# A change to a kernel

A Trainium2 kernel in raw Bass. Each change is traced through the code before it is run; then its result is given, and at the end why.

## The inputs

From the reference program:

~~~python
kernel_name = 'mk_adj_preln_d1_adj_r2_d87f23'
_drawn_inputs = setup_inputs
def setup_inputs(seed: int=0):
    np.random.seed(seed)
    _w = jnp.asarray
    def _rec_inputs():
        import jax
        import jax.numpy as jnp
        _gk = jax.random.key(seed)
        x = -0.0002928 + 1 * jax.random.normal(jax.random.fold_in(_gk, 1), (4096, 512), jnp.float32)
        _a = jax.random.bernoulli(jax.random.fold_in(_gk, 2), 0.000976562, (4096, 4096))
        _a = jnp.logical_or(_a, jnp.swapaxes(_a, -1, -2))
        _a = jnp.logical_or(_a, jnp.eye(4096, dtype=bool))
        _af = _a.astype(jnp.float32)
        adj = _af
        return (x, adj)
    x, adj = _rec_inputs()
    def _L0_gnn_setup():
        import jax, jax.numpy as jnp
        import numpy as np
        import math
        SENT_DIM = 512
        N_SENT = 2048
        key = jax.random.key(seed)
        ks = jax.random.split(key, 8)
        D = SENT_DIM
        s = 1.0 / math.sqrt(D)
        return {'sent_embed': jax.random.normal(ks[0], (N_SENT, D), dtype=jnp.float32), 'adj_tensor': jax.random.randint(ks[1], (N_SENT, N_SENT), 0, 2).astype(jnp.float32), 'W_q': jax.random.uniform(ks[2], (D, D), jnp.float32, -s, s), 'b_q': jax.random.uniform(ks[3], (D,), jnp.float32, -s, s), 'W_k': jax.random.uniform(ks[4], (D, D), jnp.float32, -s, s), 'b_k': jax.random.uniform(ks[5], (D,), jnp.float32, -s, s), 'W_v': jax.random.uniform(ks[6], (D, D), jnp.float32, -s, s), 'b_v': jax.random.uniform(ks[7], (D,), jnp.float32, -s, s)}
    _L0_gnn_all = _L0_gnn_setup()
    _L0_gnn_in = {k: v for k, v in _L0_gnn_all.items() if k in ('W_q', 'b_q', 'W_k', 'b_k', 'W_v', 'b_v')}
    del _L0_gnn_all
    return {'x': x, 'adj': adj, 'L0_gnn_W_q': _L0_gnn_in['W_q'], 'L0_gnn_b_q': _L0_gnn_in['b_q'], 'L0_gnn_W_k': _L0_gnn_in['W_k'], 'L0_gnn_b_k': _L0_gnn_in['b_k'], 'L0_gnn_W_v': _L0_gnn_in['W_v'], 'L0_gnn_b_v': _L0_gnn_in['b_v']}
def setup_inputs(seed=0):
    import zlib
    import numpy as np
    out = dict(_drawn_inputs(seed))
    spreads = {}
    factors = {'L0_gnn_W_q': 5.579,
     'L0_gnn_b_q': 8.0,
     'L0_gnn_W_k': 5.623,
     'L0_gnn_b_k': 8.0,
     'L0_gnn_b_v': 3.31}
    for name, (base, spread) in spreads.items():
        noise = np.random.default_rng([zlib.crc32(name.encode()), seed]).standard_normal(out[name].shape)
        drawn = base * np.exp(spread * noise) if base else spread * noise
        out[name] = jnp.asarray(drawn.astype(out[name].dtype))
    for name, factor in factors.items():
        out[name] = (out[name] * factor).astype(out[name].dtype)
    return out
~~~

## The kernel

This version passes the check below. Parts that the changes do not touch are left out, as marked.

~~~python
from contextlib import ExitStack
import concourse.bass as bass
from concourse import mybir
F32 = mybir.dt.float32
F16 = mybir.dt.float16
I32 = mybir.dt.int32
ALU = mybir.AluOpType
ACT = mybir.ActivationFunctionType
AX_X = mybir.AxisListType.X
ABSMAX = bass.bass_isa.ReduceOp.absmax
P = 128
NODES = 4096
DIM = 512
KC = DIM // P
TILES = NODES // P
CHUNK = 512
CHUNKS = NODES // CHUNK
BLOCKS = CHUNK // P
QUARTERS = 4
GROUP = 4
GROUPS = TILES // GROUP
EPS = 1e-5
SCALE = 1.0 / DIM ** 0.5
MASKED = -10000.0
# ... lines 25 to 29 left out
def adj_preln_attention(nc, x, adj, wq, bq, wk, bk, wv, bv, out):
    ctx = ExitStack()
    with ctx:
        def sb(name, shape, dt):
            return ctx.enter_context(nc.sbuf_tensor(name, shape, dt))
# ... lines 35 to 40 left out
        rows = sb("rows", [P, TILES, DIM], F32)
        v_pair = rows[:, :, :].bitcast(F16)
        ring = [sb(f"ring{u}", [P, NODES], F32) for u in range(2)]
        m_hi = sb("m_hi", [P, KC, DIM], F16)
        m_lo = sb("m_lo", [P, KC, DIM], F16)
# ... lines 46 to 51 left out
        t_rows = sb("t_rows", [P, DIM], F32)
        u_all = sb("u_all", [P, DIM], F32)
        x_again = [sb(f"x_again{u}", [P, DIM], F32) for u in range(2)]
        o_rows = [sb(f"o_rows{u}", [P, DIM], F32) for u in range(2)]
        ident = sb("ident", [P, P], F32)
        s_all = sb("s_all", [P, TILES], F32)
        s_tile = [sb(f"s_tile{u}", [P, 1], F32) for u in range(2)]
# ... lines 59 to 69 stand in the diff
        gain = sb("gain", [P, 1], F32)
        neg_gain = sb("neg_gain", [P, 1], F32)
        gain_inv = sb("gain_inv", [P, 1], F32)
        masked_at = sb("masked_at", [P, 1], F32)
        out_gain = sb("out_gain", [P, 1], F32)
        bq_bk = sb("bq_bk", [P, 1], F32)
        b_cols = sb("b_cols", [P, 2, KC], F32)
# ... lines 77 to 118 stand in the diff
        stored = [sem("stored_a"), sem("stored_b")]
        class At:
            def __init__(self, half, u):
                self.half, self.u, self.n = half, u, half * 2 + u
            def back(self, k=1):
                d = self.u - k
# ... lines 125 to 130 stand in the diff
                eng.wait_ge(s, value)
        def wide(ap3, n):
            if known(n):
# ... lines 134 to 139 left out
        def tile_of(ap3, n, a, b):
            if known(n):
                return ap3[:, n, a:b]
            return ap3[:, bass.ds(n, 1), a:b].rearrange("p o d -> p (o d)")
        block = ctx.enter_context(nc.Block())
        @block.sync
        def _(sp):
            sp.dma_start(wv_sb, wv.rearrange("(k p) n -> p k n", p=P)).then_inc(S["wv_loaded"], 16)
            sp.dma_start(bv_all[:, :], bv.rearrange("(o n) -> o n", o=1).partition_broadcast(P)
                         .rearrange("p o n -> p (o n)")).then_inc(S["bv_loaded"], 16)
            for j, b in enumerate((bq, bk)):
                sp.dma_start(b_cols[:, j, :], b.rearrange("(k p) -> p k", p=P),
                             allow_slow_non_contiguous=True).then_inc(S["bias_loaded"], 16)
            sp.dma_start(wq_sb, wq.rearrange("(k p) n -> p k n", p=P)).then_inc(S["wqk_loaded"], 16)
# ... lines 154 to 174 stand in the diff
                row, row_back, row_next = start(at.n - 2), start(at.n - 1), start(at.n + 1)
                for q in range(QUARTERS):
                    if has_next:
                        if prev:
                            after(sp, "p_ready", CHUNKS * at.back().n + 2 * q + 2)
# ... lines 180 to 192 stand in the diff
            step(At(1, 1))
            with sp.Fori(2, TILES // 2 - 1) as i:
                step(At(i, 0))
                step(At(i, 1))
            last = TILES // 2 - 1
# ... lines 198 to 201 left out
            for u in range(2):
                sp.wait_ge(stored[u], 16 * (TILES // 2))
        @block.gpsimd
        def _(pool):
            nc.gpsimd.memset(ident[:, :], 0.0).then_inc(S["ident_zero"], 1)
            nc.gpsimd.memset(zeros[:, :], 0.0).then_inc(S["zeros_ready"], 1)
            pool.wait_ge(S["ident_zero"], 1)
            nc.gpsimd.affine_select(out=ident[:, :], in_=ident[:, :], compare_op=ALU.not_equal, fill=1.0,
                                    base=0, pattern=[[-1, P]], channel_multiplier=1
                                    ).then_inc(S["ident_ready"], 1)
            for k in range(2):
# ... lines 213 to 234 stand in the diff
            pe.wait_ge(S["wv_loaded"], 16)
            for k in range(KC):
                for e in range(KC):
# ... lines 238 to 284 stand in the diff
                                       start=(k == 0 and j == 0), stop=(k == KC - 1 and j == 2))
                mm.then_inc(S["t_ready"], 1)
            def transpose_t(at):
                after(pe, "t_copied", at.n + 1)
                after(pe, "tT_lo_ready", at.n)
                for k in range(KC):
                    mm = pe.transpose(tT_bank[:, k, :], t_rows[:, k * P:(k + 1) * P], ident[:, :])
                mm.then_inc(S["tT_ready"], 1)
            def scores(at, c):
# ... lines 294 to 297 left out
                for k in range(KC):
                    for j, (a, b) in enumerate(((tT_hi, hT_hi), (tT_hi, hT_lo), (tT_lo, hT_hi))):
                        mm = pe.matmul(z_bank[c % 2][:, :], a[at.u][:, k, :], b[:, k, span],
                                       start=(k == 0 and j == 0), stop=(k == KC - 1 and j == 2))
                mm.then_inc(S["z_ready"], 1)
            def transpose_p(at, c):
                after(pe, "p_ready", CHUNKS * at.n + c + 1)
                after(pe, "pT_lo_ready", CHUNKS * at.n + c - 1)
                for b in range(BLOCKS):
                    mm = pe.transpose(pT_bank[c % 2][:, b, :], probs[c % 2][:, b * P:(b + 1) * P], ident[:, :])
# ... lines 308 to 314 stand in the diff
                    for s, (a, off) in enumerate(((pT_hi, 0), (pT_hi, DIM), (pT_lo, 0))):
                        mm = pe.matmul(o_bank[at.u][:, :], a[c % 2][:, b, :], v_pair[:, j, off:off + DIM],
                                       start=(c == 0 and b == 0 and s == 0),
                                       stop=(c == CHUNKS - 1 and b == BLOCKS - 1 and s == 2))
                mm.then_inc(S["pv_done"], 1)
            def step(at, own=True, prev=True, older=True, fold=True):
                for c in range(CHUNKS):
                    if own:
                        scores(at, c)
                    if prev:
                        transpose_p(at.back(), c)
                    if c == 0 and older:
                        weigh_v(at.back(2), CHUNKS - 1)
                    if c > 0 and prev:
                        weigh_v(at.back(), c - 1)
                    if c == 2 and fold:
# ... lines 331 to 342 stand in the diff
            with pe.Fori(1, TILES // 2 - 1) as i:
                step(At(i, 0))
                step(At(i, 1))
            last = TILES // 2 - 1
            step(At(last, 0))
            step(At(last, 1), fold=False)
            step(At(last + 1, 0), own=False, fold=False)
            weigh_v(At(last, 1), CHUNKS - 1)
        @block.scalar
# ... lines 352 to 388 stand in the diff
            def exp(at, c):
                if c == 0:
                    after(act, "max_ready", at.n + 1)
                after(act, "pT_ready", CHUNKS * at.n + c - 1)
                nc.scalar.activation(probs[c % 2][:, :], ring[at.u][:, c * CHUNK:(c + 1) * CHUNK], ACT.Exp,
                                     bias=neg_max[at.u][:, 0:1], scale=gain[:, 0:1],
                                     accum_out=sums[at.u][:, c:c + 1]).then_inc(S["p_ready"], 1)
            def high_p(at, c):
                after(act, "pT_ready", CHUNKS * at.n + c + 1)
# ... lines 398 to 433 stand in the diff
            seq = [0]
            def link(ins):
                seq[0] += 1
                ins.then_inc(S["scale_seq"], 1)
                dve.wait_ge(S["scale_seq"], seq[0])
            def flat(ap3):
                return ap3.rearrange("p k n -> p (k n)")
            def magnitude(k):
                after(dve, "mag_reduced", k + 1)
                link(v.tensor_reduce(top[k][:, :], mag_all[k][:, :], AX_X, ALU.max))
                link(v.tensor_scalar(top[k][:, :], top[k][:, :], TINY, None, ALU.max))
                link(v.tensor_scalar(up_inv[k][:, :].bitcast(I32), top[k][:, :].bitcast(I32), EXPONENT, None,
                                     ALU.bitwise_and))
# ... lines 447 to 452 stand in the diff
                for k in range(KC):
# ... lines 454 to 572 stand in the diff
                after(dve, "tT_hi_ready", at.n + 1)
                v.tensor_tensor(tT_lo[at.u][:, :, :], tT_bank[:, :, :], tT_hi[at.u][:, :, :], ALU.subtract
                                ).then_inc(S["tT_lo_ready"], 1)
            def mask(at, c):
# ... lines 577 to 583 left out
                v.scalar_tensor_tensor(out=part, in0=z_bank[c % 2][:, :], scalar=s_tile[at.u][:, 0:1], in1=part,
                                       op0=ALU.add, op1=ALU.mult).then_inc(S["scored"], 1)
# ... lines 586 to 596 left out
            def finish_max(at):
                after(dve, "masked", CHUNKS * at.n + CHUNKS)
                v.tensor_scalar(neg_max[at.u][:, :], run_max[at.u][:, CHUNKS - 1:CHUNKS], neg_gain[:, 0:1], None,
                                ALU.mult).then_inc(S["max_ready"], 1)
# ... lines 601 to 605 left out
            def row_gain(at):
                after(dve, "p_ready", CHUNKS * at.n + CHUNKS)
                v.tensor_reduce(row_sum[:, :], sums[at.u][:, :], AX_X, ALU.add).then_inc(S["sum_ready"], 1)
                after(dve, "sum_ready", at.n + 1)
                v.reciprocal(row_inv[:, :], row_sum[:, :]).then_inc(S["inv_ready"], 1)
# ... lines 611 to 641 stand in the diff
    import concourse.bacc as _bacc
    from concourse import mybir as _mybir
# ... lines 644 to 654 left out
~~~

## The check

Each version is built for the chip and then run in the instruction-level simulator with its race detector on. The run must end, and the outputs must be finite and agree with the reference within bounds. A version can fail by a data race, a semaphore race, a deadlock, NaN or inf, wrong values, a read of memory that it has not written, or a refusal by the build. The simulator fills memory that was never written with NaN and refuses most reads of bytes that still belong to an earlier tile. The race detector takes semaphore waits and drains, with what follows from them, as order. Queue order serves between TensorE's matmuls and transposes, except in the row-tile case below; on another engine it does not order a compute instruction's write after an earlier compute instruction's read, whatever the distance. It also counts as data races, when nothing orders them, two engines on one PSUM bank and 32-partition quadrant, reads included; two matmuls from different row tiles of one tiling mode into one bank and quadrant; and two Pool instructions in which different Q7 cores both read or both write the same 16 partitions, the cores being counted from each operand's start partition. A wait on an engine's compute instruction covers its earlier compute instructions. Most reads of SBUF or PSUM bytes last written under another tensor's name are refused, padding included.

## Change 1, to the kernel above

~~~diff
--- before.py
+++ after.py
@@ -59,11 +59,14 @@
         run_max = [sb(f"run_max{u}", [P, CHUNKS], F32) for u in range(2)]
         neg_max = [sb(f"neg_max{u}", [P, 1], F32) for u in range(2)]
         sums = [sb(f"sums{u}", [P, CHUNKS], F32) for u in range(2)]
+        bv_all = sb("bv_all", [P, DIM], F32)
         row_sum = sb("row_sum", [P, 1], F32)
         row_inv = sb("row_inv", [P, 1], F32)
         row_out = [sb(f"row_out{u}", [P, 1], F32) for u in range(2)]
-        mag = [sb(f"mag{k}", [P, 4], F32) for k in range(2)]
-        mag_all = [sb(f"mag_all{k}", [P, 4], F32) for k in range(2)]
+        mag_v = sb("mag_v", [P, KC], F32)
+        mag_m = sb("mag_m", [P, KC + 1], F32)
+        mag = [mag_v, mag_m]
+        mag_all = [sb("mag_all_v", [P, KC], F32), sb("mag_all_m", [P, KC + 1], F32)]
         top = [sb(f"top{k}", [P, 1], F32) for k in range(2)]
         up = [sb(f"up{k}", [P, 1], F32) for k in range(2)]
         up_inv = [sb(f"up_inv{k}", [P, 1], F32) for k in range(2)]
@@ -77,42 +80,45 @@
         zeros = sb("zeros", [P, P], F32)
         stats = sb("stats", [P, GROUP, 6], F32)
         mean_var = sb("mean_var", [P, GROUP, 2], F32)
-        var_eps = sb("var_eps", [P, GROUP], F32)
-        std = sb("std", [P, GROUP], F32)
-        rstd = sb("rstd", [P, GROUP], F32)
+        mean = sb("mean", [P, TILES], F32)
+        var_eps = sb("var_eps", [P, TILES], F32)
+        root = sb("root", [P, TILES], F32)
+        rstd = sb("rstd", [P, TILES], F32)
         newton = sb("newton", [P, GROUP], F32)
-        wq_sb = ring[1][:, 0:KC * DIM].rearrange("p (k n) -> p k n", k=KC)
-        wk_sb = ring[1][:, KC * DIM:2 * KC * DIM].rearrange("p (k n) -> p k n", k=KC)
-        m_f32 = ring[0][:, 0:KC * DIM].rearrange("p (k n) -> p k n", k=KC)
-        wv_sb = ring[0][:, KC * DIM:2 * KC * DIM].rearrange("p (k n) -> p k n", k=KC)
-        wvT_hi = sb("wvT_hi", [P, KC, DIM], F16)
+        half = KC * DIM
+        wv_sb = ring[0][:, 0:half].rearrange("p (k n) -> p k n", k=KC)
+        wk_sb = ring[0][:, half:2 * half].rearrange("p (k n) -> p k n", k=KC)
+        wq_sb = ring[1][:, 0:half].rearrange("p (k n) -> p k n", k=KC)
+        wvT = ring[1][:, half:2 * half].bitcast(F16).rearrange("p (s k n) -> p s k n", s=2, k=KC)
+        wvT_hi, wvT_lo = wvT[:, 0], wvT[:, 1]
+        m_f32 = rows[:, TILES - GROUP:TILES, :]
         w_all = penalty[0]
         dot_waste = penalty[1]
-        bv_all = t_rows
-        b_wide = x_again[0][:, :].rearrange("p (k n) -> p k n", k=KC)
-        bk_wide = x_again[1][:, :].rearrange("p (k n) -> p k n", k=KC)
+        b_wide, bk_wide = (x_again[u][:, :].rearrange("p (k n) -> p k n", k=KC) for u in range(2))
+        normal = x_again
         v_f32 = o_rows
-        wvT_lo = sb("wvT_lo", [P, KC, DIM], F16)
         z_bank = [pb(f"z{u}", [P, CHUNK]) for u in range(2)]
         pT_bank = [pb(f"pT{u}", [P, BLOCKS, P]) for u in range(2)]
         o_bank = [pb(f"o{u}", [P, DIM]) for u in range(2)]
         t_bank = pb("t", [P, DIM])
         tT_bank = pb("tT", [P, KC, P])
-        m_bank = [z_bank[0], z_bank[1], o_bank[0], o_bank[1]]
-        wvT_bank = [pT_bank[0], pT_bank[1], t_bank[:, :].rearrange("p (k n) -> p k n", k=KC), tT_bank]
+        wvT_bank = [pT_bank[0][:, :, :], pT_bank[1][:, :, :],
+                    t_bank[:, :].rearrange("p (k n) -> p k n", k=KC), tT_bank[:, :, :]]
+        m_bank = [b.rearrange("p k n -> p (k n)") for b in wvT_bank]
         hT_bank = pT_bank
         v_bank = z_bank
         names = """wv_loaded wqk_loaded bias_loaded bv_loaded x_loaded x_back_a x_back_b
-            ident_zero ident_ready zeros_ready credits
+            ident_zero ident_ready zeros_ready
             wvT_ready wide_ready m_ready bias_products_ready
             m_copied u_copied w_copied bqbk_copied mag_ready mag_reduced scale_seq scales_ready
-            wvT_scaled_hi wvT_scaled_lo m_scaled_hi m_scaled_lo bv_scaled u_scaled
-            stats_seq var_ready std_ready normed hT_ready hT_hi_ready hT_lo_ready dots_done
-            v_ready v_summed v_hi_ready v_lo_ready s_all_ready
+            wvT_scaled_hi wvT_scaled_lo m_scaled_hi m_scaled_lo u_scaled
+            stats_ready aggregated var_ready root_ready inv_root newton_seq rstd_ready
+            normed hT_ready hT_hi_ready hT_lo_ready dots_done
+            v_ready v_copied v_lo_ready s_all_ready
             t_ready t_copied tT_ready tT_hi_ready tT_lo_ready s_tile_ready
             z_ready scored penalised masked max_ready
             p_ready pT_ready pT_hi_ready pT_lo_ready o_ready pv_done
-            sum_ready inv_ready row_out_ready relu_done added""".split()
+            sum_ready inv_ready row_out_ready o_scaled finished""".split()
         S = {n: sem(n) for n in names}
         adj_loaded = [[sem(f"adj_loaded{u}{q}") for q in range(QUARTERS)] for u in range(2)]
         x_back = [S["x_back_a"], S["x_back_b"]]
@@ -125,6 +131,8 @@
                 return At(self.half + d // 2, d % 2)
         def known(v):
             return isinstance(v, int)
+        def tile_in(g, j):
+            return At(g * (GROUP // 2) + j // 2, j % 2)
         def after(eng, name, value):
             s = S[name] if isinstance(name, str) else name
             if not known(value) or value > 0:
@@ -154,21 +162,21 @@
             sp.dma_start(wk_sb, wk.rearrange("(k p) n -> p k n", p=P)).then_inc(S["wqk_loaded"], 16)
             x_groups = x.rearrange("(g t p) d -> g p t d", t=GROUP, p=P)
             sp.dma_start(rows[:, 0:GROUP, :], x_groups[0]).then_inc(S["x_loaded"], 16)
-            with sp.Fori(1, GROUPS) as g:
+            with sp.Fori(1, GROUPS - 1) as g:
                 first = sp.snap(g * GROUP)
                 sp.wait_ge(S["x_loaded"], 16 * g)
                 sp.dma_start(rows[:, bass.ds(first, GROUP), :],
                              x_groups[bass.ds(g, 1)].rearrange("o p t d -> (o p) t d")
                              ).then_inc(S["x_loaded"], 16)
+            sp.wait_ge(S["x_loaded"], 16 * (GROUPS - 1))
+            after(sp, "m_scaled_lo", KC)
+            sp.dma_start(rows[:, TILES - GROUP:TILES, :], x_groups[GROUPS - 1]).then_inc(S["x_loaded"], 16)
             def start(n):
                 return n * P if known(n) else sp.snap(n * P)
             def load_adj(at, row, q):
                 w = NODES // QUARTERS
                 sp.dma_start(ring[at.u][:, q * w:(q + 1) * w],
                              adj[bass.ds(row, P), q * w:(q + 1) * w]).then_inc(adj_loaded[at.u][q], 16)
-            after(sp, "m_scaled_lo", 1)
-            after(sp, "m_scaled_hi", 1)
-            after(sp, "wvT_ready", KC)
             for q in range(QUARTERS):
                 load_adj(At(0, 0), 0, q)
             def step(at, has_next=True, stores=True, prev=True, reload=True):
@@ -180,13 +188,14 @@
                         load_adj(at.back(-1), row_next, q)
                     if q == 1 and stores:
                         done = at.back(2)
-                        after(sp, "added", done.n + 1)
+                        after(sp, "finished", done.n + 1)
                         sp.dma_start(out[bass.ds(row, P), :], o_rows[done.u][:, :]).then_inc(stored[done.u], 16)
                     if q == 2 and reload:
                         m = at.back()
-                        after(sp, "added", m.n - 1)
+                        after(sp, "finished", m.n - 1)
                         sp.dma_start(x_again[m.u][:, :], x[bass.ds(row_back, P), :]).then_inc(x_back[m.u], 16)
-            after(sp, "bias_products_ready", 1)
+            after(sp, "v_ready", TILES)
+            after(sp, "dots_done", TILES)
             step(At(0, 0), prev=False, stores=False, reload=False)
             step(At(0, 1), stores=False)
             step(At(1, 0))
@@ -213,22 +222,14 @@
                 after(pool, "mag_ready", k + 1)
                 nc.gpsimd.partition_all_reduce(mag_all[k][:, :], mag[k][:, :], P, ABSMAX
                                                ).then_inc(S["mag_reduced"], 1)
-            def v_low(at):
-                after(pool, "v_hi_ready", at.n + 1)
+            def low_v(at):
+                after(pool, "v_copied", at.n + 1)
                 nc.gpsimd.tensor_tensor(tile_of(v_pair, at.n, DIM, 2 * DIM), v_f32[at.u][:, :],
                                         tile_of(v_pair, at.n, 0, DIM), ALU.subtract
                                         ).then_inc(S["v_lo_ready"], 1)
             with pool.Fori(0, TILES // 2) as i:
-                v_low(At(i, 0))
-                v_low(At(i, 1))
-            def add_x(at):
-                after(pool, "relu_done", at.n + 1)
-                after(pool, x_back[at.u], 16 * at.half + 16)
-                nc.gpsimd.tensor_tensor(o_rows[at.u][:, :], o_rows[at.u][:, :], x_again[at.u][:, :],
-                                        ALU.add).then_inc(S["added"], 1)
-            with pool.Fori(0, TILES // 2) as i:
-                add_x(At(i, 0))
-                add_x(At(i, 1))
+                low_v(At(i, 0))
+                low_v(At(i, 1))
         @block.tensor
         def _(pe):
             pe.wait_ge(S["ident_ready"], 1)
@@ -238,47 +239,39 @@
                     mm = pe.transpose(wvT_bank[k][:, e, :], wv_sb[:, e, k * P:(k + 1) * P], ident[:, :])
                 mm.then_inc(S["wvT_ready"], 1)
             pe.wait_ge(S["wqk_loaded"], 32)
+            pe.wait_ge(S["wide_ready"], 2 * KC)
+            for dst, lhs, rhs in ((o_bank[0], b_wide, wk_sb), (o_bank[1], bk_wide, wq_sb)):
+                for e in range(KC):
+                    pe.matmul(dst[:, :], lhs[:, e, :], rhs[:, e, :], start=(e == 0), stop=(e == KC - 1))
+            for e in range(KC):
+                mm = pe.matmul(z_bank[0][:, 0:1], bk_wide[:, e, :], b_cols[:, 0, e:e + 1],
+                               start=(e == 0), stop=(e == KC - 1))
+            mm.then_inc(S["bias_products_ready"], 1)
             for d in range(KC):
+                after(pe, "wvT_scaled_lo", d + 1)
                 for e in range(KC):
-                    mm = pe.matmul(m_bank[d][:, :], wq_sb[:, e, d * P:(d + 1) * P], wk_sb[:, e, :],
+                    mm = pe.matmul(m_bank[d], wq_sb[:, e, d * P:(d + 1) * P], wk_sb[:, e, :],
                                    start=(e == 0), stop=(e == KC - 1))
                 mm.then_inc(S["m_ready"], 1)
-            pe.wait_ge(S["wide_ready"], 8)
-            after(pe, "wvT_scaled_lo", KC)
-            after(pe, "wvT_scaled_hi", KC)
-            for dst, lhs, rhs in ((wvT_bank[2], b_wide, wk_sb), (wvT_bank[3], bk_wide, wq_sb)):
-                for e in range(KC):
-                    pe.matmul(dst.rearrange("p k n -> p (k n)") if dst is wvT_bank[2] else
-                              dst[:, :, :].rearrange("p k n -> p (k n)"), lhs[:, e, :], rhs[:, e, :],
-                              start=(e == 0), stop=(e == KC - 1))
-            for e in range(KC):
-                mm = pe.matmul(pT_bank[0][:, 0, 0:1], bk_wide[:, e, :], b_cols[:, 0, e:e + 1],
-                               start=(e == 0), stop=(e == KC - 1))
-            mm.then_inc(S["bias_products_ready"], 1)
             def transpose_h(at):
                 after(pe, "normed", at.n + 1)
+                if known(at.n):
+                    after(pe, "m_copied", min(at.n + 1, 2))
                 after(pe, "hT_lo_ready", at.n - 1)
                 for k in range(KC):
-                    mm = pe.transpose(hT_bank[at.u][:, k, :], tile_of(rows, at.n, k * P, (k + 1) * P),
+                    mm = pe.transpose(hT_bank[at.u][:, k, :], normal[at.u][:, k * P:(k + 1) * P],
                                       ident[:, :])
                 mm.then_inc(S["hT_ready"], 1)
             def project_v(at):
                 after(pe, "hT_lo_ready", at.n + 1)
-                after(pe, "v_summed", at.n - 1)
+                after(pe, "v_copied", at.n - 1)
                 for k in range(KC):
                     for j, (a, b) in enumerate(((hT_hi, wvT_hi), (hT_hi, wvT_lo), (hT_lo, wvT_hi))):
                         mm = pe.matmul(v_bank[at.u][:, :], cols(a, k, at.n), b[:, k, :],
                                        start=(k == 0 and j == 0), stop=(k == KC - 1 and j == 2))
                 mm.then_inc(S["v_ready"], 1)
-            after(pe, "bqbk_copied", 1)
-            after(pe, "m_copied", KC)
-            for n in range(TILES):
-                transpose_h(At(n // 2, n % 2))
-                if n:
-                    project_v(At((n - 1) // 2, (n - 1) % 2))
-            project_v(At(TILES // 2 - 1, 1))
             def fold_t(at):
-                after(pe, "tT_hi_ready", at.n)
+                after(pe, "t_copied", at.n)
                 for k in range(KC):
                     for j, (a, b) in enumerate(((hT_hi, m_hi), (hT_hi, m_lo), (hT_lo, m_hi))):
                         mm = pe.matmul(t_bank[:, :], cols(a, k, at.n), b[:, k, :],
@@ -308,7 +301,7 @@
                 mm.then_inc(S["pT_ready"], 1)
             def weigh_v(at, c):
                 if c == 0:
-                    after(pe, "relu_done", at.n - 1)
+                    after(pe, "o_scaled", at.n - 1)
                 after(pe, "pT_lo_ready", CHUNKS * at.n + c + 1)
                 for b in range(BLOCKS):
                     j = c * BLOCKS + b
@@ -331,12 +324,23 @@
                         fold_t(at.back(-1))
                     if c == 3 and fold:
                         transpose_t(at.back(-1))
-            after(pe, "w_copied", 1)
-            after(pe, "u_copied", 1)
-            after(pe, "m_scaled_lo", 1)
-            after(pe, "m_scaled_hi", 1)
-            fold_t(At(0, 0))
-            transpose_t(At(0, 0))
+            def group(g, fold=False):
+                for j in range(GROUP):
+                    at = tile_in(g, j)
+                    transpose_h(at)
+                    if not (known(at.n) and at.n == 0):
+                        project_v(at.back())
+                    if fold and j == 0:
+                        fold_t(At(0, 0))
+                    if fold and j == 1:
+                        transpose_t(At(0, 0))
+            after(pe, "bqbk_copied", 1)
+            group(0)
+            with pe.Fori(1, GROUPS - 1) as g:
+                group(g)
+            after(pe, "m_scaled_lo", KC)
+            group(GROUPS - 1, fold=True)
+            project_v(tile_in(GROUPS - 1, GROUP - 1))
             after(pe, "v_lo_ready", TILES)
             step(At(0, 0), prev=False, older=False)
             step(At(0, 1), older=False)
@@ -352,37 +356,45 @@
         def _(act):
             def flat(ap3):
                 return ap3.rearrange("p k n -> p (k n)")
+            after(act, "scales_ready", 1)
+            for k in range(KC):
+                after(act, "wvT_ready", k + 1)
+                nc.scalar.activation(wvT_hi[:, k, :], flat(wvT_bank[k]), ACT.Copy, scale=up[0][:, 0:1]
+                                     ).then_inc(S["wvT_scaled_hi"], 1)
+            def square_root(g):
+                after(act, "var_ready", g + 1)
+                span = slice(g * GROUP, (g + 1) * GROUP) if known(g) else bass.ds(g * GROUP, GROUP)
+                nc.scalar.activation(root[:, span], var_eps[:, span], ACT.Sqrt).then_inc(S["root_ready"], 1)
+            square_root(0)
+            square_root(1)
             for d in range(KC):
                 after(act, "m_ready", d + 1)
-                nc.scalar.copy(m_f32[:, d, :], m_bank[d][:, :]).then_inc(S["m_copied"], 1)
-            after(act, "scales_ready", 1)
-            for k in range(KC):
-                b = wvT_bank[k] if k == 2 else wvT_bank[k][:, :, :]
-                nc.scalar.activation(wvT_hi[:, k, :], flat(b), ACT.Copy, scale=up[0][:, 0:1]
-                                     ).then_inc(S["wvT_scaled_hi"], 1)
-            def root(g):
-                after(act, "var_ready", g + 1)
-                nc.scalar.activation(std[:, :], var_eps[:, :], ACT.Sqrt).then_inc(S["std_ready"], 1)
+                nc.scalar.copy(m_f32[:, d, :], m_bank[d]).then_inc(S["m_copied"], 1)
             def high_h(at):
                 after(act, "hT_ready", at.n + 1)
                 nc.scalar.activation(wide(hT_hi, at.n), hT_bank[at.u][:, :, :], ACT.Relu
                                      ).then_inc(S["hT_hi_ready"], 1)
-            def high_v(at):
-                after(act, "v_summed", at.n + 1)
-                nc.scalar.copy(tile_of(v_pair, at.n, 0, DIM), v_f32[at.u][:, :]).then_inc(S["v_hi_ready"], 1)
-            for n in range(TILES):
-                if n % GROUP == 0 and n == 0:
-                    root(0)
-                high_h(At(n // 2, n % 2))
-                if n == 0:
-                    after(act, "scales_ready", 2)
-                    nc.scalar.activation(flat(m_hi[:, :, :]), flat(m_f32), ACT.Copy, scale=up[1][:, 0:1]
-                                         ).then_inc(S["m_scaled_hi"], 1)
-                if n:
-                    high_v(At((n - 1) // 2, (n - 1) % 2))
-                if n % GROUP == GROUP - 2 and n // GROUP + 1 < GROUPS:
-                    root(n // GROUP + 1)
-            high_v(At(TILES // 2 - 1, 1))
+            def copy_v(at):
+                after(act, "v_ready", at.n + 1)
+                nc.scalar.copy(tile_of(v_pair, at.n, 0, DIM), v_bank[at.u][:, :])
+                after(act, "v_lo_ready", at.n - 1)
+                nc.scalar.copy(v_f32[at.u][:, :], v_bank[at.u][:, :]).then_inc(S["v_copied"], 1)
+            def high_m(k):
+                after(act, "scales_ready", 2)
+                nc.scalar.activation(m_hi[:, k, :], m_f32[:, k, :], ACT.Copy, scale=up[1][:, 0:1]
+                                     ).then_inc(S["m_scaled_hi"], 1)
+            def group(g, roots=True, own_m=False, own_t=False):
+                for j in range(GROUP):
+                    at = tile_in(g, j)
+                    high_h(at)
+                    if not (known(at.n) and at.n == 0):
+                        copy_v(at.back())
+                    if own_m:
+                        high_m(j)
+                    if j == 0 and roots:
+                        square_root(g + 1)
+                    if own_t and j == 2:
+                        high_t(At(0, 0))
             def high_t(at):
                 after(act, "tT_ready", at.n + 1)
                 nc.scalar.copy(tT_hi[at.u][:, :, :], tT_bank[:, :, :]).then_inc(S["tT_hi_ready"], 1)
@@ -398,36 +410,27 @@
                 after(act, "pv_done", CHUNKS * at.n + c - 1)
                 nc.scalar.mul(pT_hi[c % 2][:, :, :], pT_bank[c % 2][:, :, :], P_SCALE
                               ).then_inc(S["pT_hi_ready"], 1)
-            def relu_out(at):
-                after(act, "pv_done", CHUNKS * at.n + CHUNKS)
-                after(act, "row_out_ready", at.n + 1)
-                after(act, stored[at.u], 16 * at.half)
-                nc.scalar.activation(o_rows[at.u][:, :], o_bank[at.u][:, :], ACT.Relu,
-                                     scale=row_out[at.u][:, 0:1]).then_inc(S["relu_done"], 1)
-            def step(at, prev=True, older=True, fold=True):
+            def step(at, prev=True, fold=True):
                 for c in range(CHUNKS):
                     if c == 4 and fold:
                         high_t(at.back(-1))
                     if prev:
                         exp(at.back(), c)
-                    if c == 1 and older:
-                        relu_out(at.back(2))
-                    if prev:
                         high_p(at.back(), c)
-            high_t(At(0, 0))
-            after(act, "v_lo_ready", TILES)
-            step(At(0, 0), prev=False, older=False)
-            step(At(0, 1), older=False)
-            step(At(1, 0))
-            step(At(1, 1))
-            with act.Fori(2, TILES // 2 - 1) as i:
+            group(0, roots=False, own_m=True)
+            with act.Fori(1, GROUPS - 1) as g:
+                group(g)
+            group(GROUPS - 1, roots=False, own_t=True)
+            copy_v(tile_in(GROUPS - 1, GROUP - 1))
+            step(At(0, 0), prev=False)
+            step(At(0, 1))
+            with act.Fori(1, TILES // 2 - 1) as i:
                 step(At(i, 0))
                 step(At(i, 1))
             last = TILES // 2 - 1
             step(At(last, 0))
             step(At(last, 1), fold=False)
             step(At(last + 1, 0), fold=False)
-            relu_out(At(last, 1))
         @block.vector
         def _(dve):
             v = nc.vector
@@ -447,6 +450,37 @@
                 link(v.tensor_scalar(up_inv[k][:, :], up_inv[k][:, :], 1.0 / HEADROOM, None, ALU.mult))
                 v.reciprocal(up[k][:, :], up_inv[k][:, :]).then_inc(S["scales_ready"], 1)
                 after(dve, "scales_ready", k + 1)
+            def row_stats(n, j):
+                v.bn_stats(stats[:, j, :], tile_of(rows, n, 0, DIM)).then_inc(S["stats_ready"], 1)
+            def aggregate(j):
+                v.bn_aggr(mean_var[:, j, :], stats[:, j, :]).then_inc(S["aggregated"], 1)
+            def group_span(g):
+                return slice(g * GROUP, (g + 1) * GROUP) if known(g) else bass.ds(g * GROUP, GROUP)
+            def group_var(g):
+                after(dve, "aggregated", GROUP * g + GROUP)
+                v.tensor_copy(mean[:, group_span(g)], mean_var[:, :, 0])
+                v.tensor_scalar(var_eps[:, group_span(g)], mean_var[:, :, 1], EPS, None, ALU.add
+                                ).then_inc(S["var_ready"], 1)
+            def group_rstd(g):
+                r, span = rstd[:, group_span(g)], group_span(g)
+                after(dve, "root_ready", g + 1)
+                v.reciprocal(r, root[:, span]).then_inc(S["inv_root"], 1)
+                after(dve, "inv_root", g + 1)
+                v.tensor_tensor(newton[:, :], r, r, ALU.mult).then_inc(S["newton_seq"], 1)
+                after(dve, "newton_seq", 2 * g + 1)
+                v.scalar_tensor_tensor(out=newton[:, :], in0=newton[:, :], scalar=-0.5, in1=var_eps[:, span],
+                                       op0=ALU.mult, op1=ALU.mult).then_inc(S["newton_seq"], 1)
+                after(dve, "newton_seq", 2 * g + 2)
+                v.scalar_tensor_tensor(out=r, in0=newton[:, :], scalar=1.5, in1=r,
+                                       op0=ALU.add, op1=ALU.mult).then_inc(S["rstd_ready"], 1)
+            def normalise(at):
+                n = slice(at.n, at.n + 1) if known(at.n) else bass.ds(at.n, 1)
+                after(dve, "hT_ready", at.n - 1)
+                after(dve, "dots_done", at.n - 1)
+                v.tensor_scalar(normal[at.u][:, :], tile_of(rows, at.n, 0, DIM), mean[:, n], rstd[:, n],
+                                ALU.subtract, ALU.mult).then_inc(S["normed"], 1)
+            def largest(dst, src):
+                return v.tensor_reduce(dst, src, AX_X, ALU.max, apply_absolute_value=True)
             dve.wait_ge(S["zeros_ready"], 1)
             dve.wait_ge(S["bias_loaded"], 32)
             for j, w in enumerate((b_wide, bk_wide)):
@@ -454,119 +488,95 @@
                     v.tensor_scalar(w[:, k, :], zeros[:, :], b_cols[:, j, k:k + 1], None, ALU.add
                                     ).then_inc(S["wide_ready"], 1)
             dve.wait_ge(S["wv_loaded"], 16)
-            dve.wait_ge(S["bv_loaded"], 16)
-            v.tensor_reduce(mag[0][:, 0:1], flat(wv_sb), AX_X, ALU.max)
-            v.tensor_reduce(mag[0][:, 1:2], flat(wv_sb), AX_X, ALU.min)
-            v.tensor_reduce(mag[0][:, 2:3], bv_all[:, :], AX_X, ALU.max)
-            link(v.tensor_reduce(mag[0][:, 3:4], bv_all[:, :], AX_X, ALU.min))
-            v.tensor_scalar(mag[0][:, 2:4], mag[0][:, 2:4], 1.0 / DIM, None, ALU.mult
-                            ).then_inc(S["mag_ready"], 1)
+            for k in range(KC):
+                last = largest(mag_v[:, k:k + 1], wv_sb[:, k, :])
+            last.then_inc(S["mag_ready"], 1)
             magnitude(0)
-            v.tensor_scalar(bv_all[:, :], bv_all[:, :], up[0][:, 0:1], None, ALU.mult
-                            ).then_inc(S["bv_scaled"], 1)
             v.tensor_scalar(out_gain[:, :], up_inv[0][:, :], 1.0 / P_SCALE, None, ALU.mult)
             for k in range(KC):
                 after(dve, "wvT_scaled_hi", k + 1)
-                b = wvT_bank[k] if k == 2 else wvT_bank[k][:, :, :]
-                v.scalar_tensor_tensor(out=wvT_lo[:, k, :], in0=flat(b), scalar=up[0][:, 0:1],
+                v.scalar_tensor_tensor(out=wvT_lo[:, k, :], in0=flat(wvT_bank[k]), scalar=up[0][:, 0:1],
                                        in1=wvT_hi[:, k, :], op0=ALU.mult, op1=ALU.subtract
                                        ).then_inc(S["wvT_scaled_lo"], 1)
-            dve.wait_ge(S["bias_products_ready"], 1)
-            v.tensor_copy(w_all[:, :], flat(tT_bank[:, :, :])).then_inc(S["w_copied"], 1)
-            v.tensor_copy(bq_bk[:, :], pT_bank[0][:, 0, 0:1]).then_inc(S["bqbk_copied"], 1)
-            v.tensor_copy(u_all[:, :], t_bank[:, :]).then_inc(S["u_copied"], 1)
-            dve.wait_ge(S["u_copied"], 1)
-            after(dve, "m_copied", KC)
-            v.tensor_reduce(mag[1][:, 0:1], flat(m_f32), AX_X, ALU.max)
-            v.tensor_reduce(mag[1][:, 1:2], flat(m_f32), AX_X, ALU.min)
-            v.tensor_reduce(mag[1][:, 2:3], u_all[:, :], AX_X, ALU.max)
-            link(v.tensor_reduce(mag[1][:, 3:4], u_all[:, :], AX_X, ALU.min))
-            v.tensor_scalar(mag[1][:, 2:4], mag[1][:, 2:4], 1.0 / DIM, None, ALU.mult
-                            ).then_inc(S["mag_ready"], 1)
-            STATS = 6
-            def row_stats(g):
+            for g in range(2):
                 after(dve, "x_loaded", 16 * g + 16)
                 for j in range(GROUP):
-                    ins = v.bn_stats(stats[:, j, :], tile_of(rows, g * GROUP + j, 0, DIM))
-                ins.then_inc(S["stats_seq"], 1)
-                after(dve, "stats_seq", STATS * g + 1)
-                for j in range(GROUP):
-                    ins = v.bn_aggr(mean_var[:, j, :], stats[:, j, :])
-                ins.then_inc(S["stats_seq"], 1)
-                after(dve, "stats_seq", STATS * g + 2)
-                v.tensor_scalar(var_eps[:, :], mean_var[:, :, 1], EPS, None, ALU.add
-                                ).then_inc(S["var_ready"], 1)
-            def row_rstd(g):
-                after(dve, "std_ready", g + 1)
-                v.reciprocal(rstd[:, :], std[:, :]).then_inc(S["stats_seq"], 1)
-                after(dve, "stats_seq", STATS * g + 3)
-                v.tensor_tensor(newton[:, :], rstd[:, :], rstd[:, :], ALU.mult).then_inc(S["stats_seq"], 1)
-                after(dve, "stats_seq", STATS * g + 4)
-                v.scalar_tensor_tensor(out=newton[:, :], in0=newton[:, :], scalar=-0.5, in1=var_eps[:, :],
-                                       op0=ALU.mult, op1=ALU.mult).then_inc(S["stats_seq"], 1)
-                after(dve, "stats_seq", STATS * g + 5)
-                v.scalar_tensor_tensor(out=rstd[:, :], in0=newton[:, :], scalar=1.5, in1=rstd[:, :],
-                                       op0=ALU.add, op1=ALU.mult).then_inc(S["stats_seq"], 1)
-                after(dve, "stats_seq", STATS * g + 6)
-            def normalise(g):
-                for j in range(GROUP):
-                    r = tile_of(rows, g * GROUP + j, 0, DIM)
-                    v.tensor_scalar(r, r, mean_var[:, j, 0:1], rstd[:, j:j + 1], ALU.subtract, ALU.mult
-                                    ).then_inc(S["normed"], 1)
+                    row_stats(GROUP * g + j, j)
+                    after(dve, "stats_ready", GROUP * g + j + 1)
+                    aggregate(j)
+                group_var(g)
+            group_rstd(0)
+            group_rstd(1)
+            dve.wait_ge(S["bias_products_ready"], 1)
+            after(dve, "rstd_ready", 1)
+            normalise(At(0, 0))
+            v.tensor_copy(w_all[:, :], o_bank[1][:, :]).then_inc(S["w_copied"], 1)
+            v.tensor_copy(bq_bk[:, :], z_bank[0][:, 0:1]).then_inc(S["bqbk_copied"], 1)
+            v.tensor_copy(u_all[:, :], o_bank[0][:, :]).then_inc(S["u_copied"], 1)
+            dve.wait_ge(S["u_copied"], 1)
+            largest(mag_m[:, KC:KC + 1], u_all[:, :])
+            for k in range(KC):
+                after(dve, "m_copied", k + 1)
+                last = largest(mag_m[:, k:k + 1], m_f32[:, k, :])
+            link(last)
+            v.tensor_scalar(mag_m[:, KC:KC + 1], mag_m[:, KC:KC + 1], 1.0 / DIM, None, ALU.mult
+                            ).then_inc(S["mag_ready"], 1)
+            magnitude(1)
+            link(v.tensor_scalar(gain[:, :], up_inv[1][:, :], SCALE, None, ALU.mult))
+            v.tensor_scalar(neg_gain[:, :], gain[:, :], -1.0, None, ALU.mult)
+            link(v.reciprocal(gain_inv[:, :], gain[:, :]))
+            v.tensor_scalar(masked_at[:, :], gain_inv[:, :], MASKED, None, ALU.mult)
+            v.tensor_scalar(u_all[:, :], u_all[:, :], up[1][:, 0:1], None, ALU.mult
+                            ).then_inc(S["u_scaled"], 1)
             def row_dot(at):
                 after(dve, "normed", at.n + 1)
-                v.scalar_tensor_tensor(out=dot_waste[:, :], in0=tile_of(rows, at.n, 0, DIM), scalar=0.0,
+                after(dve, "dots_done", at.n)
+                at_n = slice(at.n, at.n + 1) if known(at.n) else bass.ds(at.n, 1)
+                v.scalar_tensor_tensor(out=dot_waste[:, :], in0=normal[at.u][:, :], scalar=0.0,
                                        in1=w_all[:, :], op0=ALU.max, op1=ALU.mult,
-                                       accum_out=s_all[:, at.n:at.n + 1]).then_inc(S["dots_done"], 1)
+                                       accum_out=s_all[:, at_n]).then_inc(S["dots_done"], 1)
             def low_h(at):
                 after(dve, "hT_hi_ready", at.n + 1)
                 v.scalar_tensor_tensor(out=wide(hT_lo, at.n), in0=hT_bank[at.u][:, :, :], scalar=0.0,
                                        in1=wide(hT_hi, at.n), op0=ALU.max, op1=ALU.subtract
                                        ).then_inc(S["hT_lo_ready"], 1)
-            def sum_v(at):
-                after(dve, "v_ready", at.n + 1)
-                after(dve, "v_lo_ready", at.n - 1)
-                v.tensor_tensor(v_f32[at.u][:, :], v_bank[at.u][:, :], bv_all[:, :], ALU.add
-                                ).then_inc(S["v_summed"], 1)
-            dve.wait_ge(S["bv_scaled"], 1)
-            dve.wait_ge(S["w_copied"], 1)
-            row_stats(0)
-            row_rstd(0)
-            for n in range(TILES):
-                g = n // GROUP
-                if n % GROUP == 0:
-                    normalise(g)
-                low_h(At(n // 2, n % 2))
-                row_dot(At(n // 2, n % 2))
-                if n:
-                    sum_v(At((n - 1) // 2, (n - 1) % 2))
-                if n % GROUP == GROUP - 2 and g + 1 < GROUPS:
-                    row_stats(g + 1)
-                if n % GROUP == GROUP - 1 and g + 1 < GROUPS:
-                    row_rstd(g + 1)
-                if n == 0:
-                    magnitude(1)
-                    link(v.tensor_scalar(gain[:, :], up_inv[1][:, :], SCALE, None, ALU.mult))
-                    v.tensor_scalar(neg_gain[:, :], gain[:, :], -1.0, None, ALU.mult)
-                    link(v.reciprocal(gain_inv[:, :], gain[:, :]))
-                    v.tensor_scalar(masked_at[:, :], gain_inv[:, :], MASKED, None, ALU.mult)
-                    v.tensor_scalar(u_all[:, :], u_all[:, :], up[1][:, 0:1], None, ALU.mult
-                                    ).then_inc(S["u_scaled"], 1)
-                if n == 1:
-                    after(dve, "m_scaled_hi", 1)
-                    v.scalar_tensor_tensor(out=flat(m_lo[:, :, :]), in0=flat(m_f32), scalar=up[1][:, 0:1],
-                                           in1=flat(m_hi[:, :, :]), op0=ALU.mult, op1=ALU.subtract
-                                           ).then_inc(S["m_scaled_lo"], 1)
-            sum_v(At(TILES // 2 - 1, 1))
-            after(dve, "dots_done", TILES)
-            v.tensor_scalar(s_all[:, :], s_all[:, :], bq_bk[:, 0:1], up[1][:, 0:1], ALU.add, ALU.mult
-                            ).then_inc(S["s_all_ready"], 1)
-            dve.wait_ge(S["s_all_ready"], 1)
-            dve.wait_ge(S["u_scaled"], 1)
+            def low_m(k):
+                after(dve, "m_scaled_hi", k + 1)
+                v.scalar_tensor_tensor(out=m_lo[:, k, :], in0=m_f32[:, k, :], scalar=up[1][:, 0:1],
+                                       in1=m_hi[:, k, :], op0=ALU.mult, op1=ALU.subtract
+                                       ).then_inc(S["m_scaled_lo"], 1)
+            def group(g, stats_too=True, roots=True, own_m=False, own_t=False, more=True):
+                for j in range(GROUP):
+                    at = tile_in(g, j)
+                    if stats_too:
+                        if j == 0:
+                            after(dve, "x_loaded", 16 * g + 48)
+                        row_stats(at.n + 2 * GROUP, j)
+                    low_h(at)
+                    if j < GROUP - 1 or more:
+                        if j == GROUP - 1:
+                            after(dve, "rstd_ready", g + 2)
+                        if stats_too:
+                            after(dve, "stats_ready", at.n + 2 * GROUP + 1)
+                        normalise(at.back(-1))
+                    if stats_too:
+                        aggregate(j)
+                    row_dot(at)
+                    if j == 1 and roots:
+                        group_rstd(g + 1)
+                    if own_m:
+                        low_m(j)
+                    if own_t and j == 1:
+                        copy_t(At(0, 0))
+                    if own_t and j == 2:
+                        low_t(At(0, 0))
+                if stats_too:
+                    group_var(g + 2)
             def copy_t(at):
                 after(dve, "t_ready", at.n + 1)
                 after(dve, "tT_ready", at.n)
                 v.tensor_tensor(t_rows[:, :], t_bank[:, :], u_all[:, :], ALU.add).then_inc(S["t_copied"], 1)
+            def copy_s(at):
                 col = s_all[:, at.n:at.n + 1] if known(at.n) else s_all[:, bass.ds(at.n, 1)]
                 v.tensor_copy(s_tile[at.u][:, :], col).then_inc(S["s_tile_ready"], 1)
             def low_t(at):
@@ -611,31 +621,61 @@
                 after(dve, "inv_ready", at.n + 1)
                 v.tensor_tensor(row_out[at.u][:, :], row_inv[:, :], out_gain[:, :], ALU.mult
                                 ).then_inc(S["row_out_ready"], 1)
-            def step(at, own=True, prev=True, fold=True):
+            def finish(at):
+                after(dve, stored[at.u], 16 * at.half)
+                after(dve, "row_out_ready", at.n + 1)
+                after(dve, "pv_done", CHUNKS * at.n + CHUNKS)
+                v.scalar_tensor_tensor(out=o_rows[at.u][:, :], in0=o_bank[at.u][:, :],
+                                       scalar=row_out[at.u][:, 0:1], in1=bv_all[:, :],
+                                       op0=ALU.mult, op1=ALU.add).then_inc(S["o_scaled"], 1)
+                after(dve, x_back[at.u], 16 * at.half + 16)
+                after(dve, "o_scaled", at.n + 1)
+                v.scalar_tensor_tensor(out=o_rows[at.u][:, :], in0=o_rows[at.u][:, :], scalar=0.0,
+                                       in1=x_again[at.u][:, :], op0=ALU.max, op1=ALU.add
+                                       ).then_inc(S["finished"], 1)
+            def step(at, own=True, prev=True, fold=True, older=True):
                 for c in range(CHUNKS):
                     if c == 3 and fold:
                         copy_t(at.back(-1))
+                        copy_s(at.back(-1))
                     if own:
                         mask(at, c)
                         if c == CHUNKS - 1:
                             finish_max(at)
                     if prev:
                         low_p(at.back(), c)
+                    if c == 1 and older:
+                        finish(at.back(2))
                     if c == 4 and fold:
                         low_t(at.back(-1))
                 if prev:
                     row_gain(at.back())
-            copy_t(At(0, 0))
-            low_t(At(0, 0))
-            step(At(0, 0), prev=False)
-            step(At(0, 1))
-            with dve.Fori(1, TILES // 2 - 1) as i:
+            dve.wait_ge(S["w_copied"], 1)
+            dve.wait_ge(S["u_scaled"], 1)
+            group(0, roots=False, own_m=True)
+            with dve.Fori(1, GROUPS - 2) as g:
+                group(g)
+            group(GROUPS - 2, stats_too=False)
+            group(GROUPS - 1, stats_too=False, roots=False, own_t=True, more=False)
+            after(dve, "dots_done", TILES)
+            v.tensor_scalar(s_all[:, :], s_all[:, :], bq_bk[:, 0:1], up[1][:, 0:1], ALU.add, ALU.mult
+                            ).then_inc(S["s_all_ready"], 1)
+            dve.wait_ge(S["s_all_ready"], 1)
+            copy_s(At(0, 0))
+            dve.wait_ge(S["bv_loaded"], 16)
+            after(dve, "v_lo_ready", TILES)
+            step(At(0, 0), prev=False, older=False)
+            step(At(0, 1), older=False)
+            step(At(1, 0))
+            step(At(1, 1))
+            with dve.Fori(2, TILES // 2 - 1) as i:
                 step(At(i, 0))
                 step(At(i, 1))
             last = TILES // 2 - 1
             step(At(last, 0))
             step(At(last, 1), fold=False)
             step(At(last + 1, 0), own=False, fold=False)
+            finish(At(last, 1))
 _INS = ["x", "adj", "L0_gnn_W_q", "L0_gnn_b_q", "L0_gnn_W_k", "L0_gnn_b_k", "L0_gnn_W_v", "L0_gnn_b_v"]
 def kernel(**inputs):
     import numpy as _np
~~~

### Trace

1. Hunks in order.
 - SBUF: `bv_all` gets its own tensor. `mag_v` [P,4] and `mag_m` [P,5] are new. `mean`, `var_eps`, `root`, `rstd` become [P,32].
 - Views: `wv_sb`/`wk_sb` in `ring[0]`; `wq_sb` and `wvT` (F16 hi, lo) in `ring[1]`; `m_f32` in `rows[:, 28:32]`; `normal = x_again`; `m_bank` on the `wvT_bank` banks.
 - Semaphores renamed: `stats_ready`, `aggregated`, `newton_seq`, `rstd_ready`, `v_copied`, `o_scaled`, `finished` and others.
 - SP: the last x group loads after `m_scaled_lo`; `step` waits for `v_ready` and `dots_done`.
 - Pool: `add_x` is gone.
 - PE: bias products move to the o and z banks; projection is looped by group; fold 0 sits in group 7.
 - ACT: `copy_v` replaces `high_v`; `relu_out` is gone.
 - DVE: statistics run two groups ahead, `normalise` goes into `normal`, `finish` is new.

2. Space. `wvT_hi`/`wvT_lo` free 8192 bytes per partition. `bv_all` takes 2048 and the vectors a few hundred, so the total shrinks. `half` = 2048 fp32 = 4096 F16 = 2·4·512, so the `wvT` shape is exact. All overlays are views of one tensor each.

3. Ring overwrites. `load_adj(At(0,0))` writes `ring[0]` after `after(sp, "m_scaled_lo", KC)`. `low_m` waits for `m_scaled_hi`, ACT `high_m` follows the m copies, and those wait for `m_ready` 4. So PE has finished with `wv_sb` and `wk_sb`. `ring[1]` is reloaded after `v_ready` 32, when the last `project_v` has read `wvT`. Both orders hold.

4. `m_f32` in rows 28..31. The SP loop g=1..6 fills rows 4..27 only. Group 7 loads after four `low_m`, whose DVE wait also covers the earlier `largest` reads; ACT's reads precede through `m_scaled_hi`. DVE `group(g)` waits for x_loaded 16g+48: 48 at g=0, 128 at g=5, and eight loads give 128. Does the late load block DVE? `low_m(3)` falls in `group(0)`, before g=5, so no cycle.

5. Startup PSUM. PE fills `wvT_bank[k]`, ACT reads it, and DVE reads it after `wvT_scaled_hi`. PE rewrites bank d after `wvT_scaled_lo` d+1. Bias products go to o0, o1 and z0; PE waits for `bqbk_copied` before group 0, hence before `project_v(0)` writes z0. `transpose_h(0)` waits for m_copied 1 and `transpose_h(1)` for 2, covering pT0 and pT1. t and tT are reused after `m_scaled_lo` 4. The o banks come after `v_lo_ready`, long after the u and w copies. Per the Trainium skill's PSUM page, two engines on one bank and quadrant collide even when both read; each such pair here has a semaphore.

6. `normal` over `b_wide`/`bk_wide`. `normalise(0)` follows `dve.wait_ge(S["bias_products_ready"], 1)`, the last PE read of both. For tile n, `normalise` waits for hT_ready n-1 (transposes through n-2) and dots_done n-1 (dots through n-2). At n=30 these are 29 and 29, freeing slot 0 from tile 28. SP refills `x_again` only after `v_ready` 32 and `dots_done` 32.

7. DVE statistics, where queue order is not enough.
 - `row_stats(8,0)` overwrites `stats[:,0]` read by the aggregate of tile 4; `group_var(1)` waited for `aggregated` 8.
 - `aggregate(0)` in group 0 overwrites `mean_var[:,0]` read by `group_var(1)`; the wait for stats_ready 9 lands on a later DVE instruction and covers it. Startup uses stats_ready 5 likewise.
 - `newton` for group 1 is rewritten after inv_root 2, an instruction later than its last read.
 - `mean` is read after `rstd_ready`, which covers the unsignalled copy.
 - `dot_waste` is ordered by `after(dve, "dots_done", at.n)`.

8. Group counts. Groups 0 and 1 are handled at startup. DVE groups g=0..5 make statistics for 2..7, ending at row 23+8=31. ACT `square_root(g+1)` runs for g=1..6, making 2..7; DVE `group_rstd(g+1)` runs for g=1..5 and for 6, also 2..7. `normalise(28)` waits for rstd_ready 8. Every count is reached.

9. Rows turned into v. ACT overwrites tile n after `v_ready` n+1, which follows `normed` through the transpose, so `bn_stats` and `normalise` reads of row n are over. `v_f32[u]` is rewritten after v_lo_ready n-1, Pool's read of n-2. PE rewrites z[u] after v_copied n-1. Pool's write of the low half follows `v_copied`.

10. Deadlock in group 7. PE j=0: transpose 28, project 27, fold 0; j=1: transpose 29, project 28, `transpose_t(0)`, which waits for t_copied 1. DVE j=1: `low_h(29)`, `normalise(30)`, dot 29, `copy_t(0)`; its needs were issued earlier on PE. ACT j=2: `high_h(30)`, `copy_v(29)`, `high_t(0)`; PE's transpose 30 has its input from DVE j=1. DVE j=2 then runs `low_t(0)`. In group 0, `high_m(j)` follows `copy_v(j-1)`, which needs transpose j, fed by `normalise(j)` one DVE iteration before `low_m(j)`. No cycle.

11. Main loop. `fold_t` now waits for t_copied n, exactly the last read of `t_bank`; `t_rows` is still guarded by tT_ready n. `weigh_v(n,0)` waits for o_scaled n-1, so tile n-2 has left `o_bank[u]`. DVE `finish(t-2)` at step t, c=1 needs pv_done 8(t-2)+8, produced by PE at step t, c=0, which needs only earlier DVE work (`low_t`, `mask`, `low_p`) and ACT work from step t. x_back for t-2 is issued by SP at step t-1, q=2; the store wait before it is tile t-3, finished in DVE step t-1. This closes too.

12. `finish` buffers. The first write to `o_rows` waits for the previous store (`stored` 16·half); tiles 0 and 1 are covered by `v_lo_ready` TILES. The second instruction waits for o_scaled n+1 before its read. `row_out[u]` is rewritten two tiles on, after that same wait. Operands: one PSUM input, one SBUF input and a [P,1] scalar, within the single-PSUM-input rule of the Trainium skill's PSUM page. Tile 31 is finished after the loops.

13. Values. Softmax weights sum to one, so adding unscaled `bv_all` after `row_out` equals the bias inside v. ReLU then adding x is kept. u comes from o0 (b_wide·wk) and w from o1 (bk_wide·wq), matching the old roles. `apply_absolute_value` maxima replace max and min pairs. Dropping bv from the first scale leaves no biased v needing it.

14. Build questions. `normalise` passes `mean[:, bass.ds(n,1)]` as a scalar pointer and `row_dot` passes a dynamic `accum_out`; `wide` is now called with a loop index and its other branch is left out. Nothing printed forbids a register offset here, and each operand stays on partition 0 with element alignment. This remains the open risk.

15. Forecast. The riskiest access is `normal` over the wide biases and later `x_again`; `bias_products_ready`, then `hT_ready`/`dots_done`, then SP's pair of waits close it. No race or cycle was found; the residual doubt is a refusal of a dynamic scalar operand. A pass is expected.

Verdict before the run: it passes the check (chance of passing: 77 in 100).

### Result

The version passed the check.

## Why change 1 passed

A near version failed with a data race:

~~~text
RaceCondition: Single-core race (core 0)
WRITE(penalty1) without proper synchronization with prior op WRITE(penalty1) which is DVE instruction #252, but this WRITE is only synchronized with DVE instructions through #251.
[cut]
~~~

From that version to this one:

~~~diff
--- before.py
+++ after.py
@@ -531,4 +531,5 @@
             def row_dot(at):
                 after(dve, "normed", at.n + 1)
+                after(dve, "dots_done", at.n)
                 at_n = slice(at.n, at.n + 1) if known(at.n) else bass.ds(at.n, 1)
                 v.scalar_tensor_tensor(out=dot_waste[:, :], in0=normal[at.u][:, :], scalar=0.0,
~~~

The easiest break is `dot_waste`, the view of `penalty[1]` that every `row_dot` overwrites on the Vector engine. The check's rule is that only waits and drains order such accesses.

The older kernel was ordered indirectly. `sum_v` of tile n-1 stood after `row_dot` of tile n, and ACT's `high_v` waited for `v_summed` before the next `high_h`, which the next `low_h` needed. The change removes `sum_v`; `copy_v` waits on `v_ready` and `v_lo_ready`, neither of which follows the latest dot.

Most dots remain covered through `normalise`: called for tile n+1 it waits for `dots_done` n, so dot n-1 has ended before dot n. The last trip, tile 31, has `more=False` and no `normalise`. The latest such wait is then the one for tile 31, value 30, which covers dots through tile 29. `low_h` of tile 31 follows only `normed` 32, whose instruction stands just before dot 30.

That fits the near version's message: the earlier write to `penalty1` is #252, and the sync reaches #251. So the pair is likely dot 30 and dot 31, with #251 the `normalise` of tile 31. Here `after(dve, "dots_done", at.n)` waits for 31 and orders it.

The trace in hindsight. The forecast was right. Step 7 decided this point by quoting `after(dve, "dots_done", at.n)` for `dot_waste`, though it did not find that only the last trip depends on it. Step 6's counts, 29 and 29 at tile 30, recount correctly.

Step 14's doubt about a register offset in `mean[:, bass.ds(n,1)]`, in `accum_out` and in `wide` rested, for `wide` alone, on a left-out branch; the result settles that the build and the simulator accept them. Step 15 named another access, `normal`, as the riskiest. A run on the chip is not run.

To carry over. When a change removes an instruction whose completion another engine waited for, check each scratch output on the first engine that this wait ordered, and test the trips where a flag such as `more=False` skips the substitute wait.
